# A change to a kernel

A Trainium2 kernel in Tile. Each change is traced through the code before it is run; then its result is given, and at the end why.

## The inputs

From the reference program:

~~~python
kernel_name = 'mk_xattn_ffn_d1_seqx_r4_3b9cda'
~~~

The reference program's inputs, by name, type and shape:

~~~text
x: float32 [8, 256, 512]
ctx_2048: float32 [8, 256, 512]
mask_Bx1x2048_fk1: float32 [8, 1, 512]
L0_xattn_Wq: float32 [256, 256]
L0_xattn_bq: float32 [256]
L0_xattn_Wk: float32 [256, 256]
L0_xattn_bk: float32 [256]
L0_xattn_Wv: float32 [256, 256]
L0_xattn_bv: float32 [256]
L0_ffn_router_w: float32 [8, 512]
L0_ffn_shared_gate: float32 [352, 512]
L0_ffn_shared_up: float32 [352, 512]
L0_ffn_shared_down: float32 [512, 352]
L0_ffn_w_gate: float32 [8, 352, 512]
L0_ffn_w_up: float32 [8, 352, 512]
L0_ffn_w_down: float32 [8, 512, 352]
~~~

## The kernel

This version passes the check below. Parts that the changes do not touch are left out, as marked.

~~~python
from collections import deque
from contextlib import ExitStack
import concourse.bass as bass
import concourse.tile as tile
from concourse import mybir
from concourse.masks import make_identity, make_upper_triangular
from concourse._compat import with_exitstack
F32 = mybir.dt.float32
BF16 = mybir.dt.bfloat16
I32 = mybir.dt.int32
AF = mybir.ActivationFunctionType
ALU = mybir.AluOpType
AX = mybir.AxisListType
PSUM = bass.MemoryType.PSUM
P = 128
B, C, T = 8, 256, 512
HEADS, HD = 16, 16
E, I = 8, 352
NKC = T // P
ICH = [(0, 128), (128, 128), (256, 96)]
ECH = [(0, 128), (128, 128), (I - 128, 128)]
BIG = 1.0e6
EPS = 1e-5
NG = 4
NSTEP = 4
NB = B - 1
NS = 2 * B - 1
ROWS = NS * P
NOWHERE = 1 << 20
NT = 2 * NS + E - 1
@with_exitstack
def xattn_ffn_kernel(
# ... lines 33 to 35 left out
    src: bass.AP,
    mask: bass.AP,
    Wq: bass.AP,
    bq: bass.AP,
    Wk: bass.AP,
    bk: bass.AP,
    Wv: bass.AP,
    bv: bass.AP,
    router_w: bass.AP,
    shared_gate: bass.AP,
    shared_up: bass.AP,
    shared_down: bass.AP,
    w_gate: bass.AP,
    w_up: bass.AP,
    w_down: bass.AP,
    out: bass.AP,
):
    nc = tc.nc
    ctx.enter_context(tc.manual_schedule())
    def pool(name, bufs, **kw):
        return ctx.enter_context(tc.tile_pool(name=name, bufs=bufs, **kw))
    const = pool("const", 1)
    wts = pool("wts", 1)
    one = pool("one", 1)
    two = pool("two", 2)
    three = pool("three", 3)
    four = pool("four", 4)
    five = pool("five", 5)
    six = pool("six", 6)
    dram = pool("dram", 1, space=bass.MemoryType.DRAM)
    ps_s = pool("ps_s", 1, space=PSUM)
    ps_av = pool("ps_av", 1, space=PSUM)
    ps_m = pool("ps_m", 2, space=PSUM)
    ring = deque([1, 2, 0])
    def bank(shape, dt, name, own=False):
        ring.rotate(-1)
        i = 0 if own else ring[-1]
        if i == 0:
            return ps_m.tile(shape, dt, tag="long", name=name, bufs=1)
        if i in (3, 4):
            return ps_s.tile(shape, dt, tag=f"s{i - 2}", name=name)
        if i == 5:
            return ps_av.tile(shape, dt, tag="av", name=name)
        return ps_m.tile(shape, dt, tag="mm", name=name)
    turn = [0]
    def evacuate(dst, ps):
        turn[0] ^= 1
        if turn[0]:
            nc.vector.tensor_copy(dst, ps)
        else:
            nc.scalar.copy(dst, ps)
    S = {}
    def load_batch(b, queues=None):
        q1, q2 = queues or (nc.sync, nc.sync)
        xt = two.tile([P, 2, T], F32, tag="x", name=f"x{b}")
        q1.dma_start(out=xt, in_=x[b].rearrange("(h p) t -> p h t", p=P))
        mb = one.tile([P, T], F32, tag="mb", name=f"mb{b}")
        q2.dma_start(out=mb, in_=mask[b, 0].partition_broadcast(P))
        ct = one.tile([P, 2, T], F32, tag="ctx", name=f"ctx{b}")
        q1.dma_start(out=ct, in_=src[b].rearrange("(h p) t -> p h t", p=P))
        S[b] = {"x": xt, "mb": mb, "ctx": ct}
    def load_square(W, queue=nc.scalar):
        nat = five.tile([P, 2, C], F32, tag="acc", name="wnat")
        queue.dma_start(out=nat, in_=W.rearrange("(o p) c -> p o c", p=P))
        return nat
    S[0] = {
        "x": two.tile([P, 2, T], F32, tag="x", name="x0"),
        "mb": one.tile([P, T], F32, tag="mb", name="mb0"),
        "ctx": one.tile([P, 2, T], F32, tag="ctx", name="ctx0"),
    }
    mrow = three.tile([P, T], F32, tag="e", name="mrow")
    bflat = three.tile([2 * NG, 4, HD], F32, tag="e", name="bflat")
    rnat = three.tile([E, T], F32, tag="e", name="rnat")
    nc.vector.memset(mrow, 0.0)
    top = const.tile([P, P], F32, name="top")
    nc.vector.memset(top, 0.0)
    nc.vector.memset(top[:1, :], 1.0)
    nc.sync.dma_start(out=mrow[:1, :], in_=mask[0])
    wq_nat = load_square(Wq)
    for i in range(2):
        nc.sync.dma_start(out=S[0]["x"][:, i, :], in_=x[0, i * P : i * P + P, :])
    for side, bias in enumerate((bq, bk)):
        nc.scalar.dma_start(
            out=bflat[NG * side : NG * side + NG], in_=bias.rearrange("(c j d) -> c j d", j=4, d=HD)
        )
    wk_nat = load_square(Wk)
    for i in range(2):
        nc.sync.dma_start(out=S[0]["ctx"][:, i, :], in_=src[0, i * P : i * P + P, :])
    wv_nat = load_square(Wv, nc.sync)
    nc.sync.dma_start(out=rnat, in_=router_w)
    ident = const.tile([P, P], F32, name="ident")
    make_identity(nc, ident)
    rowis = const.tile([P, 32], F32, name="rowis")
    nc.vector.tensor_reduce(rowis, ident.rearrange("p (j r) -> p r j", j=4), AX.X, ALU.add)
    alpha = const.tile([P, 2, 2, NG // 2], F32, name="alpha")
    beta = const.tile([P, 2, 2], F32, name="beta")
    mine = const.tile([P, 2], F32, name="mine")
    mhalf = const.tile([P, 1], F32, name="mhalf")
    nc.gpsimd.memset(mhalf, -0.5)
    rank = const.tile([P, E], F32, name="rank")
    identb = const.tile([P, P], BF16, name="identb")
    before = const.tile([P, P], BF16, name="before")
    onesb = const.tile([P, P], BF16, name="onesb")
    base0 = const.tile([P, E], F32, name="base0")
    upto = const.tile([P, E, E], F32, name="upto")
    eights = const.tile([P, 8], F32, name="eights")
    thirds = const.tile([P, 3], F32, name="thirds")
    ncol = const.tile([P, 1], F32, name="ncol")
    tv = const.tile([P, NT], F32, name="tv")
    place0 = const.tile([P, 2, 2], F32, name="place0")
    twice = const.tile([P, P], BF16, name="twice")
    HZ = []
    for i in range(2):
        HZ.append(const.tile([P, I], BF16, name=f"hz{i}"))
    bvb = const.tile([P, C], F32, name="bvb")
    NM = []
    for i in range(2):
        nm = const.tile([P, NSTEP, P], F32, name=f"nm{i}")
        NM.append(nm)
    xs = dram.tile([P * P, T], BF16, name="xs")
    whose = dram.tile([E * ROWS + P, 2], F32, name="whose")
    gu16 = dram.tile([E, 2, I, T], BF16, name="gu16")
    d16 = dram.tile([E, T, I], BF16, name="d16")
    zs = dram.tile([2 * ROWS, T], BF16, name="zs")
    ACC = [[dram.tile([P, T], F32, name=f"accd{b}_{tt}") for tt in range(2)] for b in range(NB - 1)]
    scattered = {}
    def scatter(to, rows, what, **bounds):
        i = nc.gpsimd.indirect_dma_start(
            to[:, :], bass.IndirectOffsetOnAxis(ap=rows, axis=0), what, None, **bounds
        ).ins
        before = scattered.setdefault(to.name, [])
        for j in before:
            tc.declare_no_dep(i, j, reason="no row is written twice")
        before.append(i)
    terms = const.tile([P, 2, 2, NG // 2], F32, name="terms")
    odd = const.tile([P, 2], F32, name="odd")
    def row_terms():
        nc.vector.tensor_reduce(odd, rowis.rearrange("p (r a) -> p a r", a=2), AX.X, ALU.add)
        nc.vector.memset(terms, 0.0)
        for a in range(2):
            r = HD * (1 - a)
            R0, R1, R2 = (rowis[:, r + i : r + i + 1] for i in range(3))
            nc.vector.tensor_reduce(mine[:, a : a + 1], rowis[:, HD * a : HD * a + HD], AX.X, ALU.add)
            nc.vector.tensor_scalar(beta[:, 0, a : a + 1], R0, -BIG, None, ALU.mult)
            nc.vector.tensor_add(beta[:, 1, a : a + 1], R0, R1)
            for R, big in ((R1, -BIG), (R0, BIG)):
                nc.vector.scalar_tensor_tensor(
                    terms[:, 0, a], R.to_broadcast([P, 2]), big, terms[:, 0, a], ALU.mult, ALU.add
                )
            nc.vector.tensor_sub(terms[:, 1, a], terms[:, 1, a], R1.to_broadcast([P, 2]))
            nc.vector.tensor_add(beta[:, 1, a : a + 1], beta[:, 1, a : a + 1], R2)
    bnat = const.tile([2 * NG, 4, 2, HD], F32, name="bnat")
    def bias_terms():
        for a in range(2):
            nc.scalar.mul(bnat[:, :, a, :], bflat, odd[: 2 * NG, a : a + 1])
        pt = ps_m.tile([P, 2, NG // 2, 2], F32, tag="long", name="pt", bufs=1)
        nc.tensor.transpose(
            pt.rearrange("p s c a -> p (s c a)"), bnat.rearrange("r j a d -> r (j a d)"), ident[: 2 * NG, : 2 * NG]
        )
        def spread_out():
            of = lambda side: pt[:, side].rearrange("p c a -> p a c")
            nc.vector.scalar_tensor_tensor(alpha[:, 0], of(0), 0.25, terms[:, 0], ALU.mult, ALU.add)
            nc.vector.tensor_add(alpha[:, 1], of(1), terms[:, 1])
        return spread_out
    WqT = wts.tile([P, 2, 2, 4, 2, HD], F32, name="WqT")
    WkT = wts.tile([P, 2, 2, 4, 2, HD], F32, name="WkT")
    WvT = wts.tile([P, 2, C], F32, name="WvT")
    def turn_square(nat, pool, tag):
        pt = pool.tile([P, 2, 2, P], F32, tag=tag, name="pt")
        for kc in range(2):
            for oh in range(2):
                nc.tensor.transpose(pt[:, kc, oh, :], nat[:, oh, kc * P : (kc + 1) * P], ident)
        return pt.rearrange("p k o c -> p k (o c)")
    guT = wts.tile([P, E, 2, NKC, I], BF16, name="guT")
    dT = wts.tile([P, E, 3, T], BF16, name="dT")
    sguT = wts.tile([P, 2, NKC, I + E], F32, name="sguT")
    sdT = wts.tile([P, 3, T], F32, name="sdT")
    def turn_router():
        nat = rnat
        pt = ps_m.tile([P, NKC, E], F32, tag="mm", name="pt")
        for kc in range(NKC):
            nc.tensor.transpose(pt[:, kc, :], nat[:, kc * P : (kc + 1) * P], ident[:E, :E])
        nc.scalar.copy(sguT[:, 1, :, I:], pt)
    def weight_thunks():
        def up_rows(W, dst, ic):
            i0, n = ICH[ic]
            nat = five.tile([P, T], F32, tag="acc", name="wnat")
            nc.sync.dma_start(out=nat[:n, :], in_=W[i0 : i0 + n, :])
            def go():
                pt = ps_m.tile([P, NKC, P], F32, tag="mm", name="pt")
                for kc in range(NKC):
                    nc.tensor.transpose(pt[:, kc, :n], nat[:n, kc * P : (kc + 1) * P], ident[:n, :n])
                nc.scalar.copy(dst[:, :, i0 : i0 + n], pt[:, :, :n])
            return go
        def down_rows(W, dst, hc):
            nat = five.tile([P, I], F32, tag="acc", name="wnat")
            nc.sync.dma_start(out=nat, in_=W[hc * P : (hc + 1) * P, :])
            def go():
                pt = ps_m.tile([P, 3, P], F32, tag="mm", name="pt")
                for ic, (i0, n) in enumerate(ICH):
                    nc.tensor.transpose(pt[:n, ic, :], nat[:, i0 : i0 + n], ident)
                cols = slice(hc * P, (hc + 1) * P)
                nc.scalar.copy(dst[:, 0:2, cols], pt[:, 0:2, :])
                nc.scalar.copy(dst[: ICH[2][1], 2, cols], pt[: ICH[2][1], 2, :])
            return go
        def of(gate, up, down, gu, d):
            for m, W in ((0, gate), (1, up)):
                for ic in range(3):
                    yield lambda W=W, m=m, ic=ic: up_rows(W, gu[:, m], ic)
            for hc in range(NKC):
                yield lambda hc=hc: down_rows(down, d, hc)
        todo = list(of(shared_gate, shared_up, shared_down, sguT, sdT))
        ahead = deque()
        def one_more():
            while todo and len(ahead) < 4:
                ahead.append(todo.pop(0)())
            ahead.popleft()()
        return [(0.5, one_more)] * len(todo)
    def expert_weights():
        flat = lambda t: t.rearrange("a c -> (a c)").rearrange("(n m) -> n m", n=16)
        def cast(e, i):
            W, to = ((w_gate, gu16[e, 0]), (w_up, gu16[e, 1]), (w_down, d16[e]))[i]
            nc.gpsimd.dma_start(out=flat(to), in_=flat(W[e]))
        def turned(e, i):
            if i < 2:
                nc.sync.dma_start_transpose(out=guT[:, e, i], in_=gu16[e, i])
            else:
                nc.sync.dma_start_transpose(out=dT[:, e, 0:2], in_=d16[e, :, : 2 * P])
                nc.sync.dma_start_transpose(out=dT[:, e, 2], in_=d16[e, :, I - P :])
                nc.gpsimd.memset(dT[: 3 * P - I, e, 2], 0.0)
        return [[lambda e=e, i=i, f=f: f(e, i) for e in range(E) for i in range(3)] for f in (cast, turned)]
    def norm_stats(row):
        mv = four.tile([P, 2], F32, tag="mv", name="mv")
        st = two.tile([P, 6], F32, tag="st", name="st")
        nc.vector.bn_stats(st, row)
        nc.vector.bn_aggr(mv, st)
        ve = two.tile([P, 1], F32, tag="ve", name="ve")
        nc.vector.tensor_scalar(ve, mv[:, 1:2], EPS, None, ALU.add)
        rs = four.tile([P, 1], F32, tag="rs", name="rs")
        nc.gpsimd.tensor_tensor(rs, ve, mhalf, ALU.pow)
        return mv, rs
    def mask_context(b, engine=nc.gpsimd):
        s = S[b]
        for i in range(2):
            engine.tensor_mul(s["ctx"][:, i, :], s["ctx"][:, i, :], s["mb"])
    def start_stats(b, i):
        s = S[b]
        s["stats", i] = norm_stats(s["x"][:, i, :])
    def start_norm(b, engine):
        s = S[b]
        s["xm"] = xm = one.tile([P, 2, T], F32, tag="xm", name=f"xm{b}")
        for i in range(2):
            mv, rs = s["stats", i]
            engine.tensor_scalar(xm[:, i, :], s["x"][:, i, :], mv[:, 0:1], rs, ALU.subtract, ALU.mult)
        for i in range(2):
            engine.tensor_mul(xm[:, i, :], xm[:, i, :], s["mb"])
    def project_v(b, only):
        if only == 0:
            V = two.tile([P, 4, HEADS // 2, 3, HD], F32, tag="V", name=f"V{b}")
            nc.gpsimd.memset(V[:, :, :, 1, :].rearrange("p s h d -> p (s h) d"), 1.0)
            S[b]["V"] = V
        V = S[b]["V"]
        ct = S[b]["ctx"]
        by_pair = lambda t: t.rearrange("p (h o d) -> p o h d", o=2, d=HD)
        for sc in (only,):
            ps = ps_m.tile([P, C], F32, tag="mm", name="psv")
            for kc in range(2):
                nc.tensor.matmul(
                    ps, ct[:, kc, sc * P : (sc + 1) * P], WvT[:, kc, :], start=(kc == 0), stop=(kc == 1)
                )
            for odd in range(2):
                nc.vector.scalar_tensor_tensor(
                    V[:, sc, :, 2 * odd, :],
                    by_pair(bvb)[:, odd], mcol[:, b * 4 + sc : b * 4 + sc + 1], by_pair(ps)[:, odd],
                    ALU.mult, ALU.add,
                )
    QK = {}
    EXTRA = {}
    def extra_rows(G, side, engine, which=(0, 1)):
        b, g = divmod(G, NG)
        if True:
            for a in which:
                t = three.tile([P, T], F32, tag="extra", name=f"extra{side}_{G + a}")
                at, be = alpha[:, side, a, g // 2 : g // 2 + 1], beta[:, side, a : a + 1]
                if engine is nc.scalar:
                    nc.scalar.activation(t, S[b]["mb"], AF.Identity, bias=be, scale=at)
                else:
                    engine.tensor_scalar(t, S[b]["mb"], at, be, ALU.mult, ALU.add)
                EXTRA[G + a, side] = t
    def project_qk(G, side, by_parts=False):
        b, g = divmod(G, NG)
        W, rhs = ((WqT, S[b]["xm"]), (WkT, S[b]["ctx"]))[side]
        ps = ps_m.tile([P, T], F32, tag="mm", name="psk" if side else "psq")
        def product(kc):
            nc.tensor.matmul(
                ps, W[:, kc, g // 2].rearrange("p j a d -> p (j a d)"), rhs[:, kc, :],
                start=(kc == 0), stop=(kc == 1),
            )
        def rows(a):
            t = four.tile([P, T], F32, tag="qk"[side], name=f"{'qk'[side]}{G + a}")
            nc.vector.scalar_tensor_tensor(
                t, ps, mine[:, a : a + 1], EXTRA.pop((G + a, side)), ALU.mult, ALU.add
            )
            QK.setdefault(G + a, []).append(t)
        if by_parts:
            return product, rows
        for i in range(2):
            product(i)
        for a in range(2):
            rows(a)
    def row_max(G, tci, half, tag="s1", later=False):
        q, k = QK[G]
        ps = ps_s.tile([P, 2, T], F32, tag=tag, name=tag)
        for jj in range(2):
            r = slice(32 * (2 * half + jj), 32 * (2 * half + jj) + 32)
            nc.tensor.matmul(ps[:, jj, :], q[r, tci * P : (tci + 1) * P], k[r, :], start=True, stop=True)
        c0 = 64 * half + HD * (1 - G % 2) + 2
        best = lambda: nc.vector.reduce_max(NM[G % 2][:, tci, c0 : c0 + 33 : 32], ps, axis=AX.X)
        if later:
            return best
        best()
    def take_max(G):
        q, _ = QK[G]
        ps = ps_m.tile([P, T], F32, tag="mm", name="psn")
        for tci in range(NSTEP):
            nc.tensor.transpose(ps[:, tci * P : (tci + 1) * P], NM[G % 2][:, tci, :], ident)
        nc.vector.tensor_sub(q, q, ps)
    ET = {}
    def exp_scores(G, sc, half, tag="s2"):
        q, k = QK[G]
        if (G, sc) not in ET:
            ET[G, sc] = {}
        ps = ps_s.tile([P, 2, T], F32, tag=tag, name="s2")
        for jj in range(2):
            r = slice(32 * (2 * half + jj), 32 * (2 * half + jj) + 32)
            nc.tensor.matmul(ps[:, jj, :], k[r, sc * P : (sc + 1) * P], q[r, :], start=True, stop=True)
        e = three.tile([P, 2, T], F32, tag="e", name="e")
        nc.scalar.activation(e, ps, AF.Exp)
        ET[G, sc][half] = e
    AVT = {}
    def attend(G, sc):
        b, g = divmod(G, NG)
        V = S[b]["V"]
        if sc == 0:
            AVT[G] = ps_av.tile([P, T], F32, tag="av", name="av")
# ... lines 381 to 389 left out
    UT = {}
    def divide_copy(G):
        u = one.tile([P, T], F32, tag="u", name=f"u{G}")
        nc.scalar.copy(u, AVT.pop(G))
        UT[G] = u
    OT = {}
    def divide(G):
        b, g = divmod(G, NG)
        u = UT.pop(G)
        ps = ps_m.tile([P, NSTEP, P], F32, tag="mm", name="psd")
        for tci in range(NSTEP):
            nc.tensor.transpose(ps[:, tci, :], u[:, tci * P : (tci + 1) * P], ident)
        if g % 2 == 0:
            OT[b, g // 2] = one.tile([P, NSTEP, 2, 4, HD], F32, tag="O", name=f"O{G}")
        blocks = ps.rearrange("p c (h k d) -> p (c h) k d", k=4, d=HD)
        rd = two.tile([P, 2 * NSTEP, 2, 1], F32, tag="rd16", name="rd")
# ... lines 406 to 415 left out
    def residual(b, tt):
        s = S[b]
        ps = ps_m.tile([P, T], F32, tag="mm", name="psx")
        O = OT.pop((b, tt)).rearrange("p c g j d -> p c (g j d)")
        for tci in range(NSTEP):
            nc.tensor.transpose(ps[:, tci * P : (tci + 1) * P], O[:, tci, :], ident)
        acc = five.tile([P, T], F32, tag="acc", name=f"acc{b}_{tt}")
        nc.vector.tensor_add(acc, s["x"][:, tt, :], ps)
        s["acc", tt] = acc
    def token_stats(b, tt):
        S[b]["tstats", tt] = norm_stats(S[b]["acc", tt])
    def token_norm(b, tt, engine=nc.gpsimd):
        s = S[b]
        acc = s["acc", tt]
        mv, rs = s.pop(("tstats", tt))
        xn = one.tile([P, T], F32, tag="rd", name="xn")
        engine.tensor_scalar(xn, acc, mv[:, 0:1], rs, ALU.subtract, ALU.mult)
        engine.tensor_add(acc, acc, xn)
        s["xn", tt] = xn
    LATE = {}
    def late(tag, n=4):
        if tag not in LATE:
            LATE[tag] = one.tile([P, n, T], BF16, tag=tag, name="late_" + tag)
        return LATE[tag]
    def turn_tokens(b, tt):
        s = S[b]
        xn = s.pop(("xn", tt))
        if tt == 0:
            s["xT"] = two.tile([P, NKC, C], F32, tag="xT", name=f"xT{b}")
        ps = ps_m.tile([P, NKC, P], F32, tag="mm", name="pst")
        for kc in range(NKC):
            nc.tensor.transpose(ps[:, kc, :], xn[:, kc * P : (kc + 1) * P], ident)
        cols = slice(tt * P, (tt + 1) * P)
        nc.scalar.copy(s["xT"][:, :, cols], ps)
        if (b, tt) == (B - 1, 1):
            s["xTb"] = late("xm")[:, 0, :].rearrange("p (k n) -> p k n", n=P)
            nc.vector.tensor_copy(s["xTb"], ps)
        else:
            s["xnb", tt] = three.tile([P, T], BF16, tag="xnb", name="xnb")
            (nc.vector if b == B - 1 else nc.gpsimd).tensor_copy(s["xnb", tt], xn)
    def route(b, tts=(0, 1)):
        n = len(tts)
        sm = lambda nm, k=E: one.tile([P, n, k], F32, tag=f"r{n}_" + nm, name=nm)
        wide = lambda t: t.to_broadcast([P, n, E])
        rank2 = rank.rearrange("p (o e) -> p o e", o=1).to_broadcast([P, n, E])
        both = one.tile([P, 2, n, E], F32, tag=f"r{n}_hit", name="hit")
        t = {}
        def logits():
            ps = ps_m.tile([P, n, E], F32, tag="mm", name="psr")
            for i, tt in enumerate(tts):
                cols = slice(tt * P, (tt + 1) * P)
                if "logT" in S[b]:
                    nc.tensor.transpose(ps[:, i, :], S[b]["logT"][:, cols], ident[:E, :E])
                else:
                    for kc in range(NKC):
                        nc.tensor.matmul(
# ... lines 472 to 476 left out
        def shift():
            w, m = t["w"], sm("m", 1)
            nc.vector.reduce_max(m[:, :, 0], w, axis=AX.X)
            nc.vector.tensor_sub(w, w, wide(m))
            nc.scalar.activation(w, w, AF.Exp)
        def weights():
            w, m = t["w"], sm("m", 1)
            nc.vector.reduce_sum(m[:, :, 0], w, axis=AX.X)
            nc.vector.reciprocal(m, m)
            nc.vector.tensor_mul(w, w, wide(m))
        def pick(i):
            left = t["w"] if i == 0 else t["left"]
            best = sm("best", 1)
            t[i] = hit = both[:, i]
            nc.vector.reduce_max(best[:, :, 0], left, axis=AX.X)
            nc.vector.tensor_tensor(hit, left, wide(best), ALU.is_equal)
            nc.vector.tensor_mul(hit, hit, rank2)
        def first(i):
            first, hit = sm("first", 1), t[i]
            nc.vector.reduce_max(first[:, :, 0], hit, axis=AX.X)
            nc.vector.tensor_tensor(hit, hit, wide(first), ALU.is_equal)
            if i == 0:
                t["left"] = sm("left")
                nc.vector.scalar_tensor_tensor(t["left"], hit, -2.0, t["w"], ALU.mult, ALU.add)
        def combine():
            nc.vector.tensor_add(t[0], t[0], t[1])
            comb16 = one.tile([P, n, E], BF16, tag=f"r{n}_comb16", name="comb16")
            nc.vector.tensor_mul(comb16, t["w"], t[0])
            S[b]["comb"] = comb = sm("comb")
            nc.vector.tensor_copy(comb, comb16)
        def of_choice(x):
            return x.rearrange("p (o t) e -> p o t e", o=1).to_broadcast([P, 2, n, E])
        def share():
            w16 = one.tile([P, n, E], BF16, tag=f"r{n}_comb16", name="comb16")
            nc.vector.tensor_copy(w16, t["w"])
            part = one.tile([P, 2, n, E], F32, tag=f"r{n}_part", name="part")
            nc.vector.scalar_tensor_tensor(part, both, 0.5, of_choice(w16), ALU.mult, ALU.mult)
            t["who"] = who = two.tile([P, 2, n, 2], F32, tag=f"r{n}_who", name="who")
            nc.vector.reduce_sum(who[:, :, :, 1], part, axis=AX.X)
            nc.vector.tensor_scalar(
                who[:, :, :, 0], place0[:, :, tts[0] : tts[0] + n], float(2 * b * C), None, ALU.add
            )
            t["h16"] = h16 = one.tile([P, n, E], BF16, tag=f"r{n}_h16", name="h16")
            nc.vector.tensor_add(h16, t[0], t[1])
        def count():
            h16 = t["h16"]
            ps = ps_m.tile([P, n + 1, E], F32, tag="mm", name="psc")
            for i in range(n + 1):
                for j in range(min(i + 1, n)):
                    nc.tensor.matmul(
                        ps[:, i], before if i == j else onesb, h16[:, j], start=(j == 0), stop=(j == min(i, n - 1))
                    )
            start = NEXT[0]
# ... lines 530 to 533 left out
            NEXT[0] = two.tile([P, E], F32, tag="r_next", name="next")
            nc.vector.tensor_add(NEXT[0], start, ps[:, n])
        def place():
            part = one.tile([P, 2, n, E], F32, tag=f"r{n}_part", name="part")
            nc.vector.tensor_mul(part, both, of_choice(t["row"]))
            pos = one.tile([P, 2, n], F32, tag=f"r{n}_pos", name="pos")
            nc.vector.reduce_sum(pos, part, axis=AX.X)
            t["pos"] = pos
            if n == 1:
                for c in range(2):
                    put(0, c)
        def put(i, c):
            at = two.tile([P, 1], I32, tag=f"r{i}{c}_at", name="at")
            nc.vector.tensor_copy(at, t["pos"][:, c, i : i + 1])
            scatter(xs, at, S[b]["xnb", tts[i]][:, :])
            scatter(whose, at, t["who"][:, c, i])
        ends = [combine] if (b, tts) == (B - 1, (1,)) else [share, count, place]
        if n == 2:
            ends += [lambda i=i, c=c: put(i, c) for i in range(2) for c in range(2)]
# ... lines 553 to 557 left out
    PACKED = (NT + 7) // 8
    THIRDS = (NT + 2) // 3
    NEXT = [base0]
    M = {}
    def expert_map():
        sm = lambda nm, n: one.tile([P] + n, F32, tag="m_" + nm, name=nm)
# ... lines 564 to 566 left out
        def tiles():
            n = t["n"] = sm("n", [E])
            nc.vector.tensor_sub(n, NEXT[0], base0)
            full = sm("wide", [E, NS])
            thr = row8(tv[:, :NS]).to_broadcast([P, E, NS])
            nc.vector.tensor_scalar(n, n, 1.0 / P, None, ALU.mult)
            nc.vector.tensor_tensor(full, col(n).to_broadcast([P, E, NS]), thr, ALU.is_gt)
            nc.vector.reduce_sum(n, full, axis=AX.X)
        def ends():
            part = sm("part", [E, E])
            nc.vector.tensor_mul(part, upto, row8(t["n"]).to_broadcast([P, E, E]))
            t["end"] = end = sm("end", [E])
            nc.vector.reduce_sum(end, part, axis=AX.X)
            t["shift"] = shift = sm("shift", [E])
            nc.vector.tensor_sub(shift, end, t["n"])
            nc.vector.scalar_tensor_tensor(shift, shift, float(P), base0, ALU.mult, ALU.subtract)
        def experts():
            t["past"] = past = sm("wide", [NT, E - 1])
# ... lines 585 to 592 left out
            M["e"] = ei = one.tile([P, PACKED], I32, tag="m_ei", name="ei")
# ... lines 594 to 596 left out
        def rows():
# ... lines 598 to 604 left out
            nc.vector.reduce_sum(r, past, axis=AX.X)
            nc.vector.scalar_tensor_tensor(r, tv, float(P), r, ALU.mult, ALU.subtract)
            nc.vector.tensor_scalar(r, r, float(E * ROWS), None, ALU.min)
            packed = sm("r3", [THIRDS, 3])
            nc.vector.tensor_mul(packed, r3, row8(thirds).to_broadcast([P, THIRDS, 3]))
            p = sm("p3", [THIRDS])
            nc.vector.reduce_sum(p, packed, axis=AX.X)
            M["row"] = ri = one.tile([P, THIRDS], I32, tag="m_ri", name="ri")
            nc.vector.tensor_copy(ri, p)
        return [(0.0, f) for f in (tiles, ends, experts, rows)]
    def expert_tiles():
        XT, HT = {}, {}
        AHEAD = 3
        ROW, EIGHT = [], []
        def fetch(t):
            if t >= NT:
                return
            if t == 0:
                ROW.extend(numbers(M["row"], THIRDS, mybir.EngineType.SP, P**3 - 1))
            v = ROW[t // 3]
            row = (v // P ** (t % 3)) % P * P if t % 3 else v % P * P
            XT[t] = late("ctx")[:, t % 4, :].rearrange("p (k n) -> p k n", n=P)
            nc.sync.dma_start_transpose(out=XT[t], in_=xs[bass.ds(row, P), :])
        def whom():
            n = E * NS + 1
            rows = one.tile([P, P, 2], F32, tag="m_rows", name="rows")
            nc.sync.dma_start(out=rows[:n], in_=whose.rearrange("(n p) w -> n p w", p=P))
            pick = one.tile([P, NT], F32, tag="m_pick", name="pick")
            nc.vector.tensor_scalar(pick[:n], M["r"][:n], ncol[:n], None, ALU.is_equal)
            def go():
                ps = bank([P, 2, NT], F32, "pwho")
                for w in range(2):
                    nc.tensor.matmul(ps[:, w], rows[:n, :, w], pick[:n], start=True, stop=True)
                M["to"] = to = one.tile([P, NT], I32, tag="m_to", name="to")
                nc.vector.tensor_copy(to, ps[:, 0])
                M["weight"] = weight = one.tile([P, NT], F32, tag="m_weight", name="weight")
                nc.vector.tensor_copy(weight, ps[:, 1])
            M["whom"] = go
        flat = lambda W: W.rearrange("p e a b c -> p (e a b c)" if len(W.shape) == 5 else "p e a b -> p (e a b)")
        GU, DN = (2 * NKC * I, flat(guT)), (3 * T, flat(dT))
        FIRST = {}
        def numbers(what, n, engine, top):
            why = "experts and rows are bounded where they are counted"
            _, v = nc.values_load_multi_w_load_instructions(
                what[0:1, 0:n], engines=(engine,), min_val=0, max_val=top,
                skip_runtime_bounds_check_because=why,
            )
            return v
        def experts():
            EIGHT.extend(numbers(M["e"], PACKED, mybir.EngineType.PE, 8**8 - 1))
        def weights_of(t, W, n, at):
            per, cols = W
            if t >= NT:
                at += (t - NT) * per
                return cols[:, at : at + n]
            if (t, per) not in FIRST:
                v, i = EIGHT[t // 8], t % 8
                first = nc.tensor.to_reg(((v // 8**i) % 8 if i else v % 8) * per)
                FIRST[t, per] = nc.tensor.snap(
                    first, min_val=0, max_val=(E - 1) * per, guaranteed_mod_val=0, out_of_modulus=per
                )
            return cols[:, bass.ds(FIRST[t, per] + at, n)]
        def gate_up_of(t):
            xT = XT.pop(t) if t < NT else S[B - 1]["xTb"]
            pg = bank([P, I], F32, "eg")
            pu = bank([P, I], F32, "eu")
# ... lines 671 to 676 left out
            th = two.tile([P, I], F32, tag="th", name="eth")
            nc.scalar.activation(th, pg, AF.Tanh, scale=0.5)
            nc.vector.scalar_tensor_tensor(HZ[t % 2], th, 1.0, pu, ALU.add, ALU.mult)
            fetch(t + AHEAD)
        def turn_h(t):
            ps = bank([P, 3, P], BF16 if t < NT else F32, "pht")
            for ic, (i0, n) in enumerate(ECH):
                h = HZ[t % 2][:, i0 : i0 + n]
                if t < NT:
                    nc.tensor.transpose(ps[:, ic, :], h, identb)
                else:
                    nc.tensor.matmul(ps[:, ic, :], h, M["diag"][:, t - NT, :], start=True, stop=True)
            HT[t] = two.tile([P, 3, P], BF16, tag="hT", name="hT")
            if t < NT:
                evacuate(HT[t], ps)
            else:
                nc.scalar.copy(HT[t], ps)
        def down_of(t):
            ht = HT.pop(t)
            if t == NT:
                M["sum"] = bank([P, T], F32, "sum", True)
            ps = bank([P, T], F32, "ey") if t < NT else M["sum"]
            for ic in range(3):
                nc.tensor.matmul(
# ... lines 701 to 703 left out
            if t < NT:
                y = (late("mb", 2)[:, t % 5, :] if t % 5 < 2 else late("xm")[:, t % 5 - 1, :])
                nc.scalar.activation(y, ps, AF.Copy, scale=M["weight"][:, t : t + 1])
                scatter(zs, M["to"][:, t : t + 1], y, bounds_check=2 * ROWS - 1, oob_is_err=False)
        def stream(first, end):
            todo = []
            for t in range(first, end + 2):
                if t < end:
                    todo.append((1.3, lambda t=t: gate_up_of(t)))
                if first + 2 <= t:
                    todo.append((0.7, lambda t=t: down_of(t - 2)))
                if first + 1 <= t <= end:
                    todo.append((0.2, lambda t=t: turn_h(t - 1)))
            return todo
        def weighted():
            M["diag"] = diag = one.tile([P, E, P], BF16, tag="u", name="diag")
            for e in range(E):
                nc.vector.tensor_scalar(diag[:, e, :], identb, S[B - 1]["comb"][:, 0, e : e + 1], None, ALU.mult)
            nc.gpsimd.tensor_scalar(twice, identb, 2.0, None, ALU.mult)
        return lambda: [fetch(t) for t in range(AHEAD)], whom, experts, weighted, stream(0, NT + E)
    def give_back():
        halves = [(b, tt) for b in range(B) for tt in range(2)][:NS]
        room = deque(
            [four.tile([P, T], F32, tag=tag, name="again") for tag in "qk" for _ in range(3)]
        )
        for _ in range(3):
            e = three.tile([P, 2, T], F32, tag="e", name="again2")
            room.extend(e[:, i, :] for i in range(2))
        byrow = zs.rearrange("(r c) t -> r c t", c=2)
        Z = []
        def rooms(pool, tag, n, tiles=1):
            for _ in range(tiles):
                z = pool.tile([P, n, 2, T], BF16, tag=tag, name="z_" + tag)
                Z.extend(z[:, j] for j in range(n))
        def all_rooms():
            rooms(two, "V", 3, 2)
            rooms(three, "extra", 1, 3)
            rooms(two, "xT", 2)
            rooms(two, "x", 2)
            rooms(five, "acc", 1)
            rooms(one, "O", 1)
        def again(b, tt):
            S[b]["acc", tt] = a = room.popleft()
            nc.gpsimd.dma_start(out=a, in_=ACC[b][tt])
        def results(n):
            if not Z:
                all_rooms()
            nc.sync.dma_start(out=Z[n], in_=byrow[n * P : (n + 1) * P])
        def add(n, c):
            b, tt = halves[n]
            a = S[b]["acc", tt]
            nc.vector.tensor_add(a, a, Z[n][:, c, :])
            if c == 1:
                nc.sync.dma_start(out=out[b, tt * P : (tt + 1) * P, :], in_=a)
        n = range(NS)
        return (
# ... lines 760 to 763 left out
    def shared_units(b, own):
        s, t = S[b], {}
        n = ICH[2][1]
        more = E if b < B - 1 else 0
        def product(ps, m, ic, more=0):
            i0, n = ICH[ic]
            return [
                lambda kc=kc: nc.tensor.matmul(
                    ps, sguT[:, m, kc, i0 : i0 + n + more], s["xT"][:, kc, :], start=(kc == 0), stop=(kc == NKC - 1)
                )
                for kc in range(NKC)
            ]
        def gate():
            th = two.tile([P, 2, C], F32, tag="th", name="th")
            nc.scalar.activation(th, t[0], AF.Tanh, scale=0.5)
            t["th"] = th
        def first():
            nc.vector.scalar_tensor_tensor(t["h"][:, 0:2, :], t["th"], 1.0, t[1], ALU.add, ALU.mult)
        def rest(m):
            if m == 0:
                t["h"] = one.tile([P, 3, C], F32, tag="hs", name="h")
                t["gu"] = bank([P, 2, C], F32, "pgu", own)
                return product(t["gu"][:n, m, :], m, 2)
            return product(t["gu"][: n + more, m, :], m, 2, more)
        def last():
            th = two.tile([P, C], F32, tag="th", name="th")
            nc.scalar.activation(th[:n, :], t["gu"][:n, 0, :], AF.Tanh, scale=0.5)
            nc.vector.scalar_tensor_tensor(t["h"][:n, 2, :], th[:n, :], 1.0, t["gu"][:n, 1, :], ALU.add, ALU.mult)
            if more:
                s["logT"] = logT = one.tile([E, C], F32, tag="logT", name="logT")
                nc.scalar.copy(logT, t["gu"][n : n + E, 1, :])
        def part(m, ic):
            if ic == 0:
                t[m] = bank([P, 2, C], F32, "pg" if m == 0 else "pu", own)
            return product(t[m][:, ic, :], m, ic)
        def fine(begin, end=None):
            todo = []
            def go(kc):
                if kc == 0:
                    todo.extend(begin())
                todo[kc]()
                if kc == NKC - 1 and end:
                    end()
            return [(0.43, lambda kc=kc: go(kc)) for kc in range(NKC)]
        def down(tt, ic):
            i0, n = ICH[ic]
            if ic == 0:
                if b < B - 1 or tt == 0:
                    t["y"] = bank([P, T], F32, "psy", own)
                else:
                    t["y"] = M["sum"]
                if b == B - 1 and tt == 0:
                    for c in range(2):
                        nc.tensor.matmul(t["y"], twice, own_results(c), start=(c == 0), stop=False)
            nc.tensor.matmul(
                t["y"], t["h"][:n, ic, tt * P : (tt + 1) * P], sdT[:n, ic, :],
                start=(ic == 0 and b < B - 1), stop=(ic == 2),
            )
            if ic == 2:
                acc = s["acc", tt]
                if b == B - 1 and tt == 0:
                    for i, queue in enumerate((nc.sync, nc.scalar)):
                        cols = slice(i * T // 2, (i + 1) * T // 2)
                        nc.vector.scalar_tensor_tensor(
                            acc[:, cols], t["y"][:, cols], 0.5, acc[:, cols], ALU.mult, ALU.add
                        )
                        queue.dma_start(out=out[b, tt * P : (tt + 1) * P, cols], in_=acc[:, cols])
                    return
                nc.vector.scalar_tensor_tensor(acc, t["y"], 0.5, acc, ALU.mult, ALU.add)
                if b < NB - 1:
                    nc.sync.dma_start(out=ACC[b][tt], in_=acc)
                if b == B - 1:
                    nc.sync.dma_start(out=out[b, tt * P : (tt + 1) * P, :], in_=acc)
        return (
            fine(lambda: rest(0)) + fine(lambda: rest(1), last)
            + fine(lambda: part(0, 0)) + fine(lambda: part(0, 1), gate)
            + fine(lambda: part(1, 0)) + fine(lambda: part(1, 1), first)
            + [(0.86, lambda tt=tt, ic=ic: down(tt, ic)) for tt in range(2) for ic in range(3)]
        )
    last = B * NG
    LEAD = 2
    STEPS = 8 * NG
    SHARED = [
        (8, 1), (9, 3), (10, 1), (11, 3),
        (13, 3), (15, 3), (16, 1), (21, 1),
        (24, 1), (26, 1), (27, 1), (28, 1), (29, 4),
        (31, 2), (STEPS, 1), (STEPS + 5, 2), (STEPS + 7, 1),
    ]
    SOONER = [
        (8, 2), (9, 2), (10, 1), (11, 3),
        (13, 1), (15, 2), (17, 2), (19, 2), (21, 1), (23, 2), (25, 2), (26, 1), (27, 1), (28, 1), (29, 1),
    ]
    def spread(plan, items, at):
        items = [go for _, go in items]
        for n, count in at:
            while len(plan) <= n:
                plan.append([])
            for _ in range(count):
                plan[n].append(items.pop(0))
        assert not items
    def busy(n, into=None):
        for _ in range(n):
            nc.tensor.transpose(into or idle, ident, ident)
    idle = ps_av.tile([P, P], F32, tag="av", name="idle")
    def square(nat, dst, scale, *where):
        pt = turn_square(nat, *where)
        for kc in range(2):
            for a in range(2):
                by_row = pt[:, kc, :].rearrange("p (c a j d) -> p c a j d", c=2, a=2, j=4)[:, :, a]
                at = dst[:, kc, :, :, a, :]
                if scale == 1.0:
                    nc.scalar.copy(at, by_row)
                else:
                    nc.scalar.mul(at, by_row, scale)
    s0 = S[0]
    s0["xm"] = one.tile([P, 2, T], F32, tag="xm", name="xm0")
    def shifted(i):
        mv, rs = s0["stats", i]
        nc.vector.scalar_tensor_tensor(
            s0["xm"][:, i, :], s0["x"][:, i, :], mv[:, 0:1], s0["mb"], ALU.subtract, ALU.mult
        )
    def scaled(i):
        nc.scalar.mul(s0["xm"][:, i, :], s0["xm"][:, i, :], s0["stats", i][1])
    row_terms()
    busy(6)
    ps = ps_m.tile([P, T], F32, tag="mm", name="psm")
    nc.tensor.matmul(ps, top, mrow, start=True, stop=True)
    nc.scalar.copy(s0["mb"], ps)
    busy(2)
    start_stats(0, 0)
    shifted(0)
    spread_out = bias_terms()
    square(wq_nat, WqT, 0.25, ps_s, "s2")
    start_stats(0, 1)
    scaled(0)
    spread_out()
    shifted(1)
    busy(4)
    square(wk_nat, WkT, 1.0, ps_s, "s1")
    busy(10)
    scaled(1)
    mask_context(0, nc.vector)
    extra_rows(0, 0, nc.scalar, (0,))
    extra_rows(0, 1, nc.scalar, (0,))
    q_part, q_rows = project_qk(0, 0, True)
    k_part, k_rows = project_qk(0, 1, True)
    q_part(0)
    wv = turn_square(wv_nat, ps_s, "s2")
    busy(4)
    q_part(1)
    q_rows(0)
    for kc in range(2):
        k_part(kc)
    k_rows(0)
    busy(8)
    nc.scalar.copy(WvT, wv)
    extra_rows(0, 0, nc.scalar, (1,))
    extra_rows(0, 1, nc.scalar, (1,))
    q_rows(1)
    for nm in NM:
        nc.gpsimd.memset(nm, 0.0)
    for e in range(E):
        nc.gpsimd.memset(rank[:, e : e + 1], float(E - e))
    nc.gpsimd.tensor_copy(identb, ident)
    make_upper_triangular(nc, before, 1.0, diag=False)
    nc.gpsimd.memset(onesb, 1.0)
    nc.gpsimd.memset(upto, 0.0)
    for e in range(E):
        nc.gpsimd.memset(base0[:, e : e + 1], float(ROWS * e))
        nc.gpsimd.memset(upto[:, e, : e + 1], 1.0)
    for i in range(8):
        nc.gpsimd.memset(eights[:, i : i + 1], float(8**i))
    for i in range(3):
        nc.gpsimd.memset(thirds[:, i : i + 1], float(P ** (i - 1)))
    nc.gpsimd.iota(ncol, [[0, 1]], channel_multiplier=P, allow_small_or_imprecise_dtypes=True)
    nc.gpsimd.iota(tv, [[1, NT]], channel_multiplier=0, allow_small_or_imprecise_dtypes=True)
    nc.gpsimd.iota(place0, [[1, 2], [2 * P, 2]], channel_multiplier=2, allow_small_or_imprecise_dtypes=True)
    mnat = five.tile([B * 4, P], F32, tag="acc", name="mnat")
    nc.sync.dma_start(out=mnat, in_=mask.rearrange("b o (c p) -> (b o c) p", p=P))
    mcol = const.tile([P, B * 4], F32, name="mcol")
    nc.sync.dma_start(out=bvb, in_=bv.partition_broadcast(P))
    weights = weight_thunks()
    for r in range(8):
        row_max(0, r // 2, r % 2, ("s1", "s2")[r % 2])
        if r % 2:
            weights.pop(0)[1]()
        else:
            busy(1 if r else 0)
        if r == 0:
            k_rows(1)
            pt = ps_m.tile([P, B * 4], F32, tag="long", name="pt", bufs=1)
            nc.tensor.transpose(pt, mnat, ident[: B * 4, : B * 4])
            nc.scalar.copy(mcol, pt)
        elif r == 5:
            turn_router()
    best = row_max(1, 0, 0, "s1", True)
    busy(2)
    take_max(0)
    best()
    project_v(0, 0)
    casts, turns = expert_weights()
    V_AT = [(2, 5), (2, 7), (3, 1), (3, 3)]
    blank = three.tile([P, T], BF16, tag="xnb", name="blank")
    nc.gpsimd.memset(blank, 0.0)
    nobody = five.tile([P, E * NS + 1, 2], F32, tag="acc", name="nobody")
    nc.gpsimd.memset(nobody, float(NOWHERE))
    def clear(e):
        rows = ROWS if e < E - 1 else ROWS + P
        nc.sync.dma_start(
            out=xs[e * ROWS : e * ROWS + rows, :].rearrange("(n p) t -> p n t", p=P),
            in_=blank.rearrange("p (o t) -> p o t", o=1).to_broadcast([P, rows // P, T]),
        )
        if e == 0:
            nc.sync.dma_start(out=whose.rearrange("(p n) w -> p n w", p=P), in_=nobody)
    FFN = {4: residual, 5: token_stats, 6: token_norm, 7: turn_tokens}
    later = []
    extra_rows(2, 0, nc.gpsimd)
    for b in range(B):
        plan = later + [[] for _ in range(STEPS - len(later))]
        if b == 0:
            spread(plan, [(1.0, lambda e=e: clear(e)) for e in range(E)], [(16 + 2 * e, 1) for e in range(E)])
            spread(plan, weights, [(11, 1), (13, 1), (15, 1), (27, 1), (29, 1), (31, 1)])
        if 1 <= b <= 4:
            for n in range(6):
                plan[5 * n + 1].append(casts.pop(0))
        if 2 <= b <= 5:
            for n in range(6):
                plan[5 * n + 3].append(turns.pop(0))
        if 0 < b:
            short = route(b - 1)
        if 0 < b < B - 1:
            spread(plan, short, [(n, 1) for n in (12, 13, 14, 15, 16, 17, 18, 20, 21, 21, 22, 24, 26, 28)])
            spread(plan, shared_units(b - 1, True), SHARED)
        elif b == B - 1:
            spread(plan, short, [(12, 2), (13, 2), (14, 2), (15, 2), (16, 1), (17, 1), (18, 1), (19, 1), (20, 1), (21, 1)])
            units = shared_units(b - 1, True)
            spread(plan, units[:24], SOONER)
            units = units[24:]
            sorted_last = route(b, (0,)) + expert_map()
            fetch, whom, experts, weighted, tiles = expert_tiles()
            spread(plan, sorted_last, [(23, 1), (24, 1), (25, 2), (26, 3), (27, 2), (28, 2), (29, 2), (30, 1)])
            plan[30] += [whom, fetch]
        later = plan[STEPS:]
        plan = plan[:STEPS]
        for g in range(NG):
            G = NG * b + g
            for h in range(8):
                st, half = divmod(h, 2)
                short = G == 0 and h < 6
                R = 8 * (G + 1) + h + LEAD - short
                if (G or h) and R // 8 < last:
                    row_max(R // 8, (R % 8) // 2, R % 2)
                exp_scores(G, st, half if short else 1 - half, "s2" if R // 8 < last else ("s1", "s2")[h % 2])
                if G == 0 and h == 0:
                    row_max(1, 0, 1)
                if half == 0 and st > 0:
                    attend(G, st - 1)
                if G > 0 and h == 0:
                    attend(G - 1, NSTEP - 1)
                    divide_copy(G - 1)
                if h == 8 - LEAD and G + 1 < last:
                    take_max(G + 1)
                if G > 0:
                    pb, pg = divmod(G - 1, NG)
                    if h == 1 + pg % 2:
                        divide(G - 1)
                    if pg % 2 == 1:
                        if b == pb == B - 1 and h == 5:
                            token_norm(pb, 0, nc.vector)
                        elif h + (b == pb == B - 1) in FFN:
                            FFN[h + (b == pb == B - 1)](pb, pg // 2)
                if g == 0 and h == 6 and b + 1 < B:
# ... lines 1036 to 1042 left out
                if b == 0 and g == 0 and h in (0, 5, 7):
                    project_v(0, (0, 5, 7).index(h) + 1)
                if (g, h) in V_AT and b + 1 < B:
                    project_v(b + 1, V_AT.index((g, h)))
                if g % 2 == 1 and h == 7 and G + 3 < last:
                    extra_rows(G + 3, 0, nc.gpsimd)
                if g % 2 == 0 and h == 1 and G + 2 < last:
                    extra_rows(G + 2, 1, nc.gpsimd)
                if g % 2 == 0 and h in (1, 3) and G + 2 < last:
                    project_qk(G + 2, h // 2)
                for go in plan[8 * g + h]:
                    go()
                if G == 0 and h == 5:
                    row_max(1, 3, 1)
                    busy(3, ps_m.tile([P, P], F32, tag="long", name="idle", bufs=1))
    tiles, units = deque(tiles), deque(units)
    def some(todo, n):
        for _ in range(min(n, len(todo))):
            todo.popleft()[1]()
# ... lines 1062 to 1088 left out
    by = lambda n, todo: [
        (sum(us for us, _ in todo[i : i + n]), lambda fs=todo[i : i + n]: [f() for _, f in fs])
        for i in range(0, len(todo), n)
    ]
    tiles = list(tiles)
# ... lines 1094 to 1096 left out
    for i, (us, go) in enumerate(todo):
# ... lines 1098 to 1102 left out
        while adds and (done > due or i >= len(todo) - 3):
            due += 0.5 if i < 9 else 1.0
            adds.popleft()()
_INS = [
# ... lines 1107 to 1111 left out
_OUTS = [((B, C, T), "float32")]
def kernel(**inputs):
# ... lines 1114 to 1120 left out
    for name in _INS:
        a = _np.ascontiguousarray(inputs[name])
        arrays[f"in_{name}_dram"] = a
        args.append(nc.dram_tensor(f"in_{name}_dram", a.shape, _mybir.dt.from_np(a.dtype), kind="ExternalInput").ap())
    for i, (shape, dtype) in enumerate(_OUTS):
        dt = _mybir.dt.from_np(_np.dtype(dtype))
        args.append(nc.dram_tensor(f"out_{i}_dram", shape, dt, kind="ExternalOutput").ap())
# ... lines 1128 to 1133 left out
~~~

## The check

Each version is built for the chip and then run in the instruction-level simulator with its race detector on. The run must end, and the outputs must be finite and agree with the reference within bounds. A version can fail by a data race, a semaphore race, a deadlock, NaN or inf, wrong values, a read of memory that it has not written, or a refusal by the build. The simulator fills memory that was never written with NaN and refuses most reads of bytes that still belong to an earlier tile. Tile gives a tile its slot at its first write; tiles of one tag take their slots in the order in which the code first writes them, while other ready work may be reordered; a deadlock over slots is found when the kernel is built.

## Change 1, to the kernel above

~~~diff
--- before.py
+++ after.py
@@ -110,15 +110,14 @@
     top = const.tile([P, P], F32, name="top")
     nc.vector.memset(top, 0.0)
     nc.vector.memset(top[:1, :], 1.0)
-    nc.sync.dma_start(out=mrow[:1, :], in_=mask[0])
-    wq_nat = load_square(Wq)
     for i in range(2):
         nc.sync.dma_start(out=S[0]["x"][:, i, :], in_=x[0, i * P : i * P + P, :])
+    nc.sync.dma_start(out=mrow[:1, :], in_=mask[0])
     for side, bias in enumerate((bq, bk)):
         nc.scalar.dma_start(
             out=bflat[NG * side : NG * side + NG], in_=bias.rearrange("(c j d) -> c j d", j=4, d=HD)
         )
-    wk_nat = load_square(Wk)
+    wq_nat, wk_nat = load_square(Wq), load_square(Wk)
     for i in range(2):
         nc.sync.dma_start(out=S[0]["ctx"][:, i, :], in_=src[0, i * P : i * P + P, :])
     wv_nat = load_square(Wv, nc.sync)
@@ -885,41 +884,42 @@
     def scaled(i):
         nc.scalar.mul(s0["xm"][:, i, :], s0["xm"][:, i, :], s0["stats", i][1])
     row_terms()
-    busy(6)
+    busy(9)
+    spread_out = bias_terms()
     ps = ps_m.tile([P, T], F32, tag="mm", name="psm")
     nc.tensor.matmul(ps, top, mrow, start=True, stop=True)
     nc.scalar.copy(s0["mb"], ps)
+    start_stats(0, 0)
+    spread_out()
+    shifted(0)
+    extra_rows(0, 0, nc.scalar, (0,))
     busy(2)
-    start_stats(0, 0)
-    shifted(0)
-    spread_out = bias_terms()
     square(wq_nat, WqT, 0.25, ps_s, "s2")
     start_stats(0, 1)
     scaled(0)
-    spread_out()
     shifted(1)
-    busy(4)
+    busy(3)
     square(wk_nat, WkT, 1.0, ps_s, "s1")
-    busy(10)
-    scaled(1)
+    extra_rows(0, 1, nc.scalar, (0,))
+    busy(6)
+    nc.vector.tensor_scalar(s0["xm"][:, 1, :], s0["xm"][:, 1, :], s0["stats", 1][1], None, ALU.mult)
     mask_context(0, nc.vector)
-    extra_rows(0, 0, nc.scalar, (0,))
-    extra_rows(0, 1, nc.scalar, (0,))
     q_part, q_rows = project_qk(0, 0, True)
     k_part, k_rows = project_qk(0, 1, True)
     q_part(0)
-    wv = turn_square(wv_nat, ps_s, "s2")
-    busy(4)
+    busy(2)
     q_part(1)
     q_rows(0)
     for kc in range(2):
         k_part(kc)
     k_rows(0)
-    busy(8)
-    nc.scalar.copy(WvT, wv)
     extra_rows(0, 0, nc.scalar, (1,))
     extra_rows(0, 1, nc.scalar, (1,))
+    wv = turn_square(wv_nat, ps_av, "av")
+    busy(5)
+    nc.scalar.copy(WvT, wv)
     q_rows(1)
+    k_rows(1)
     for nm in NM:
         nc.gpsimd.memset(nm, 0.0)
     for e in range(E):
@@ -948,19 +948,19 @@
         if r % 2:
             weights.pop(0)[1]()
         else:
-            busy(1 if r else 0)
+            busy(2 if r > 2 else 0)
         if r == 0:
-            k_rows(1)
             pt = ps_m.tile([P, B * 4], F32, tag="long", name="pt", bufs=1)
             nc.tensor.transpose(pt, mnat, ident[: B * 4, : B * 4])
             nc.scalar.copy(mcol, pt)
+        elif r == 2:
+            project_v(0, 0)
         elif r == 5:
             turn_router()
     best = row_max(1, 0, 0, "s1", True)
     busy(2)
     take_max(0)
     best()
-    project_v(0, 0)
     casts, turns = expert_weights()
     V_AT = [(2, 5), (2, 7), (3, 1), (3, 3)]
     blank = three.tile([P, T], BF16, tag="xnb", name="blank")
~~~

### Trace

1. Hunks, in order.
 - Loads: `mrow` now follows the two x loads on `nc.sync`. `wq_nat` (tag "acc") is loaded beside `wk_nat` on `nc.scalar`, after the biases.
 - Prologue: `busy(6)` becomes `busy(9)`. `bias_terms()` (PSUM tag "long") moves ahead of `psm` (tag "mm"). `spread_out()` moves before `shifted(0)`. The side-0 and side-1 extras for a=0 move up.
 - `scaled(1)` becomes a VectorE `tensor_scalar`, and the filler counts change.
 - `wv = turn_square(...)` moves from `ps_s`/"s2" to `ps_av`/"av", after `k_rows(0)` and the a=1 extras. It is followed by `busy(5)` and the copy to `WvT`. `k_rows(1)` moves out of the r loop.
 - r loop: the filler is `busy(2 if r > 2 else 0)`, and `project_v(0, 0)` moves to r == 2.

2. Loads. Does moving `mrow` disturb its zero fill? `nc.vector.memset(mrow, 0.0)` is still written before the DMA into `mrow[:1, :]`, so Tile has the WAW order, and the matmul with `top` reads both. Tag "acc" has 5 slots and its first writes run wq, wk, wv, mnat, then the weight rows. At r=1, `one_more` starts four wnat loads, tiles 5 to 8. Tile 5 is free; tiles 6, 7 and 8 take the slots of wq, wk and wv. Their last readers are the three `turn_square` calls, all coded before r=1. Closed.

3. Bias terms. `bias_terms` reads `odd` and `bflat`; `row_terms()` writes `odd` before it and the scalar DMA writes `bflat`. `pt` is [128, 2, 2, 2] fp32 in "long", bufs=1. Its last readers are the two vector ops of `spread_out()`, before the mnat `pt` takes "long" at r=0. `alpha` takes both sides there, before the first `extra_rows(0, 0, ...)`. `beta` and `terms` come from `row_terms`, and `s0["mb"]` is written by the scalar copy of `psm`. Each is produced first.

4. Tag "extra" has 3 slots. First writes: side 0 a0, side 1 a0, side 0 a1, side 1 a1. The fourth needs the first, which is read by `q_rows(0)`, coded earlier. Its producers (the qk products) do not need the fourth. Later `extra_rows(2, 0, nc.gpsimd)` needs the slots of side 1 a0 and side 0 a1, read by `k_rows(0)` and `q_rows(1)`. Closed by those calls.

5. New `tensor_scalar`: `xm[:, 1, :]` [128, 512] fp32 in place, scalar `s0["stats", 1][1]`, which is `rs` [128, 1] fp32 in SBUF. That is a legal per-partition scalar for VectorE. `start_stats(0, 1)` and `shifted(1)` write both inputs earlier. An exact in-place overlap leaves no shifted read, and `rs` from GpSimd is a tracked dependency.

6. Tag "mm" has 2 slots: `psm`, psq, psk, then later tiles. psq takes the free slot and psk takes psm's after the copy. At r=1 the first `go()` takes a slot whose readers include `q_rows(1)`; now both `q_rows(1)` and `k_rows(1)` stand before the loop. The r=2 `psv` needs psk released, and `k_rows(1)` is earlier. No wait against code order.

7. `project_v(0, 0)` at r == 2: `mcol` is written at r == 0, `bvb` has its DMA before the loop, `WvT` is copied after the wv transposes, and ctx is masked. `V` is first written here by memset and the two vector ops. All written first.

8. Tag "av", `ps_av = pool("ps_av", 1, ...)`: one slot. The tile holding it is `idle = ps_av.tile([P, P], F32, tag="av", name="idle")`, first written by `busy(9)`. The new wv is [128, 2, 2, 128] fp32, 512 × 4 = 2048 bytes, one bank, so size is no obstacle. Is `idle` finished when wv wants the slot?
 `busy` writes `into or idle`, and no new tile is made for it. After `wv = turn_square(wv_nat, ps_av, "av")` come:
 - `busy(5)`: five transposes into `idle`;
 - r = 4 and r = 6: `busy(2)` each into `idle` (r = 0 and 2 give 0);
 - `busy(2)` before `take_max(0)`.
 That makes 11 further TensorE writes of `idle` after wv's first write in the code.

9. With one slot, wv's first transpose has to wait for the release of `idle`. A release depends on all accessors of the tile, the 11 later writes included. Those stand behind wv's transposes on TensorE. The kernel runs under `tc.manual_schedule()`. If code order is kept on TensorE, wv waits for `idle`'s release and that release waits for transposes queued behind wv: a cycle.

10. Could the later fillers be pulled ahead of the blocked wv? They depend only on `ident` and `idle`, so a scheduler free to reorder ready work could hoist all 11. Against this, the fillers are placed for timing under a manual schedule. The one filler coded after `attend` has taken "av" (G == 0, h == 5) uses its own tile, `busy(3, ps_m.tile([P, P], F32, tag="long", ...))`, which fits a rule that `idle` cannot be used once "av" has passed on. In the version before, every `idle` write preceded the first `av` tile. Some doubt stays.

11. If the slot were instead handed over early, the later `busy(5)` would write the first 512 bytes per partition of wv's bank before `nc.scalar.copy(WvT, wv)`. That would also be a fault, so early hand-over does not rescue the version.

12. Remaining places: "s2" now holds wq's turn and then `row_max` at r=1, with wq's readers earlier. "s1" holds wk's turn and then r=0, the same way. Both are ordered.

13. Forecast: loads, extras, "mm", "long" and "acc" close. The single-slot "av" tag does not: wv needs a slot whose holder is still written by later TensorE instructions. The likeliest first failure is a slot deadlock found at build. The only way past it is hoisting the fillers, which a manual schedule makes unlikely.

Verdict before the run: it deadlocks (chance of passing: 9 in 100).

### Result

The version deadlocked.

~~~text
DeadlockException: Deadlock detected!
Tile wnat_362 (needed by I-363, InstDMACopy from kernel.py::222) is waiting for a slot of tag 'acc' of pool 'five' (bufs=5); all of that tag's slots are held by mnat_341, wnat_113, wnat_356, wnat_358, wnat_360.
Tile pt_279 (needed by I-280, InstMatmult from kernel.py::206) is waiting for a slot of tag 'av' of pool 'ps_av' (bufs=1); all of that tag's slots are held by idle_172.
If the tiles on a line above must be live at the same time, raise bufs= for their tag or give some of them another tag.
  line 1128, in kernel: with _tile.TileContext(nc) as tc:
~~~

## Trying a fix

Steps 8 and 9 found this fault: pt_279 is wv's tile and waits for the one "av" slot, held by idle_172. The "acc" line follows: wnat_362 lacks a slot because mnat_341 and wnat_113, likely wv_nat, still await transposes on TensorE.

~~~diff
--- before.py
+++ after.py
@@ -916,5 +916,5 @@
     extra_rows(0, 0, nc.scalar, (1,))
     extra_rows(0, 1, nc.scalar, (1,))
-    wv = turn_square(wv_nat, ps_av, "av")
+    wv = turn_square(wv_nat, ps_s, "s2")
     busy(5)
     nc.scalar.copy(WvT, wv)
~~~

Tag "s2" is first written by wq's turn, then wv's, then `row_max` at r == 1. The readers of wq's tile and the copy to `WvT` stand before the next writer each time, so no wait runs backwards. `idle` keeps "av" until `attend`, and wv's turn frees the "acc" slot. No PSUM is added. A second fault among the moved extras or `project_v(0, 0)` could have been hidden, but their slots close in code order. Chance of passing: 90 in 100.

The patched version passed the check.

The run confirms that moving wv's turn to "s2" removes the slot wait, and the "acc" wait goes with it. It does not prove the moved loads, extras or `project_v(0, 0)` singly, and the patched version was not run on a chip. The patch cures the fault for the check. It gives up a bank for wv apart from wq's turn and `row_max` at r == 1. Sending the later fillers to another tile would be another place to break the cycle; it was not tried.

## Why change 1 failed

By Tile's release rule, a slot is freed only after every access of its tile, and TensorE's instructions keep code order here. `idle` is still written by TensorE behind wv's first transpose, so it cannot hand over the single slot before that transpose. Before the change, wv's turn used "s2", whose earlier holder was wq's turned tile, last read by the copies of `square(wq_nat, ...)` coded before it, and no later line wrote that tile.

On a chip. The build stops while the instructions are being ordered, so no program exists and nothing reaches a chip.

The trace in hindsight. The forecast was right. Steps 8 and 9 decided it. The result settles step 10's doubt: the fillers were not hoisted past the blocked transposes. Step 11's early hand-over did not occur. Step 2's slot order fits the message, but its closure relied on the wv transposes running, so neither it nor step 13, which counts "acc" among the tags that close, foresaw the "acc" wait. Step 10's claim that every `idle` write preceded the first attention tile can be checked on printed lines only, since parts of the main body are left out. The patched version passed with one line of the change altered.

To carry over. When a tile moves to another tag, find the tile whose slot it must take, which with one buffer is the tag's current holder, and every later read or write of that tile, filler transposes included. By Tile's release rule, which waits for all accessors, a holder makes a cycle if one of its later uses cannot run before the newcomer's first write, because it stands behind that write on the same in-order engine or waits for its result.
